# Transformer layer: multi-head attention, two normalizations and a gated feed-forward network

A Trainium2 kernel in raw Bass, and a series of changes to it. Each change is traced through the code, then its result is given.

Each engine runs its own program, and only semaphores order the engines against one another. TensorE projects q and k in eight jobs of 512 tokens; the Scalar, Vector and Pool engines split each result into three bf16 parts in `prt`, which SP stores to DRAM and reloads as the rows of `kx` and `qx`. Attention then runs 16 units in 4 trips, with scores and the products with `v_pad` on TensorE, `Exp` on the Scalar engine and a running split of the row maxima on Pool. After the first normalization the feed-forward stages go through `hf` (a ring of 4 tiles) into `hid` as three parts, with `part1`, `left1`, `part2` and `hid_ready` counting the steps of each tile. The `w3` sums land in PSUM, pass through the two slots of `z` for the second normalization, and leave through `xres`.

## The inputs

The reference program's inputs, by name, type and shape:

~~~text
L0_attn_x: float32 [2, 1024, 128]
L0_attn_wq: float32 [128, 128]
L0_attn_bq: float32 [128]
L0_attn_wk: float32 [128, 128]
L0_attn_bk: float32 [128]
L0_attn_wv: float32 [128, 128]
L0_attn_bv: float32 [128]
L0_attn_wo: float32 [128, 128]
L0_attn_bo: float32 [128]
L0_ffn_w1_w: float32 [512, 128]
L0_ffn_w1_s: float32 [512]
L0_ffn_w2_w: float32 [512, 128]
L0_ffn_w2_s: float32 [512]
L0_ffn_h1_w: float32 [512, 512]
L0_ffn_h1_s: float32 [512]
L0_ffn_h2_w: float32 [512, 512]
L0_ffn_h2_s: float32 [512]
L0_ffn_w3_w: float32 [128, 512]
L0_ffn_w3_s: float32 [128]
~~~

## The kernel

This version passes the check below. Parts that the changes do not touch are left out, as marked.

~~~python
from contextlib import ExitStack
import concourse.bass as bass
from concourse import mybir
ALU = mybir.AluOpType
ACT = mybir.ActivationFunctionType
AX = mybir.AxisListType
F32 = mybir.dt.float32
BF16 = mybir.dt.bfloat16
P = 128
B, L, D = 2, 1024, 128
H, DH = 16, 8
HID = 512
TOK = B * L
SCALE = 1.0 / H ** 0.5
EPS = 1e-5
C = 512
NC_ = TOK // C
HG = 4
NG = H // HG
G_ALL = B * NG
QC = L // C
U_ALL = G_ALL * QC
KT = L // P
PARTS = 3
ROWS = DH * PARTS * PARTS
MROWS = ROWS + PARTS
QT = C // P
TURNS = HG * QT
LEAD = 7
TSTEP = 5
PER = 4
STEPS = PER * KT
ITERS = U_ALL // PER
LOAD_INC = [16 * (PARTS + 1), 16 * PARTS]
STORE_INC = 16 * PARTS
MROW_INC = 16
MT = HID // P
TILES = C // P
ST_BANK = [0, 1, 7, 1]
MAX_BANK, PV_BANK, T_BANK = 2, 6, 7
JOB_BANKS = [0, 1, 6, 7]
WO_BANK, X1T_BANK, INEXACT_BANK = [2, 3, 6, 7], [5, 4, 6, 7], 4
GATE_BANK, GELU_BANK, W3_BANK = 0, 4, 0
SLICE = {"w1": 0, "w2": 1, "h1": 2, "h2": 2 + MT, "w3": 2 + 2 * MT}
SLICES = 3 + 2 * MT
WINDOWS = (2, 3, 4, 2)
FLAGGED = 8
ORDER = [("gate", 0), ("gate", 1), ("h1", 0), ("h1", 1), ("gate", 2), ("gate", 3)]
ORDER += [("h1", c) for c in (2, 3)] + [("h2", c) for c in range(NC_)]
RING = 4
MOVES = [(0, 0, 8), (1, 0, 6), (1, 6, 7), (1, 7, 8)]
MOVED = [16 * HG * NG, 16 * HG * (NG - 1), 16 * HG, 16 * HG]
PIECES = [(3, 0, 2), (3, 2, 4)]
DVE_JOBS = [0, 1, 3]
JOBS = [("k", 0), ("k", 1), ("q", 0), ("q", 1), ("k", 2), ("k", 3), ("q", 2), ("q", 3)]
def build(nc, xT, x, wqT, wkT, wvT, woT, bq, bk, bv, bo, w1T, w2T, h1T, h2T, w3T,
          w1s, w2s, h1s, h2s, w3s, k_dram, q_dram, den_dram, out):
    with ExitStack() as ctx:
        def sb(name, shape, dt=F32):
            return ctx.enter_context(nc.sbuf_tensor(name, shape, dt))
        def sem(name):
            return ctx.enter_context(nc.semaphore(name))
        xT_sb = sb("xT_sb", [P, TOK])
        xres = sb("xres", [P, TOK // P, D])
        wq_sb, wk_sb, wv_sb = (sb(f"w{n}_sb", [P, D]) for n in "qkv")
# ... lines 66 to 81 left out
        attn = arena[1][:, 0:2 * U_ALL * C].bitcast(F32).rearrange("p (u c) -> p u c", c=C)
        probs = arena[1][:, 2 * U_ALL * C:].bitcast(F32).rearrange("p (s h c) -> p s h c", s=2, h=HG)
        prt = sb("prt", [P, 2 * PARTS * TOK], BF16)
        part = {n: prt[:, a * PARTS * TOK:(a + 1) * PARTS * TOK].rearrange("p (i t) -> p i t", i=PARTS)
                for a, n in enumerate("qk")}
        den = prt[:, 0:2 * TOK].bitcast(F32)
        x1T = prt[:, 2 * TOK:5 * TOK].rearrange("p (i t) -> p i t", i=PARTS)
        gate = prt[:, 5 * TOK:6 * TOK].bitcast(F32).rearrange("p (s c) -> p s c", s=2)
        attn_c = xT_sb
        den_c = [sb(f"den_c{n}", [P, 16 * k]) for n, k in enumerate((8, 6, 1, 1))]
        v_sb = sb("v_sb", [P, G_ALL, KT, HG * DH])
        v_pad = sb("v_pad", [P, 2, KT, HG, 32])
        negmax = sb("negmax", [P, 2, TURNS])
        zeros = sb("zeros", [P, TURNS])
        mrest = sb("mrest", [P, TURNS])
        mpart = sb("mpart", [P, 2, P // TURNS, TURNS], BF16)
        mT = sb("mT", [P, 2, P], BF16)
        x1 = v_sb[:, :, :, :].rearrange("p g k e -> p (g k e)").rearrange("p (t d) -> p t d", d=D)
        hf = sb("hf", [P, RING, C])
# ... lines 101 to 109 left out
        veps, rstd, power = sb("veps", [P, 2, TILES]), sb("rstd", [P, 2, TILES]), sb("power", [P, TILES])
        ps = ctx.enter_context(nc.psum_tensor("ps", [P, 8, C], F32))
        ps_t = ps[:, T_BANK, :].bitcast(BF16)[:, 0:P]
        in_x = [sem(f"in_x{c}") for c in range(NC_)]
        in_k, in_q, in_v = sem("in_k"), sem("in_q"), sem("in_v")
        in_bk, in_bq = sem("in_bk"), sem("in_bq")
        in_mid = sem("in_mid")
        in_ffn = sem("in_ffn")
        zeros_set = sem("zeros_set")
        rows_set = sem("rows_set")
        ones_set = sem("ones_set")
        ident_ready = sem("ident_ready")
        job_done = sem("job_done")
        v_proj = sem("v_proj")
        proj_ready = sem("proj_ready")
        split_act = sem("split_act")
        split_dve = sem("split_dve")
        split_q0 = sem("split_q0")
        split_pool = sem("split_pool")
        v_ready = sem("v_ready")
        k_out = [sem(f"k_out{b}") for b in range(B)]
        q_out = [sem(f"q_out{c}") for c in range(NC_)]
        rows_in = [[sem(f"rows_in{s}{c}") for c in range(QC)] for s in range(2)]
        v_staged = sem("v_staged")
        max_scores = sem("max_scores")
        max_taken = sem("max_taken")
        msplit_step = sem("msplit_step")
# ... lines 137 to 165 left out
        x1_split = sem("x1_split")
        x1T_ready = sem("x1T_ready")
        tile_mm = sem("tile_mm")
        tile_act = sem("tile_act")
        gated = sem("gated")
        part1 = sem("part1")
        left1 = sem("left1")
        part2 = sem("part2")
        hid_ready = sem("hid_ready")
        w3_done = sem("w3_done")
        out_ready = sem("out_ready")
        out_in = sem("out_in")
        block = ctx.enter_context(nc.Block())
        @block.sync
        def _(sp):
            xT_c = xT.rearrange("p (c t) -> c p t", c=NC_)
            sp.dma_start(xT_sb[:, 0:C], xT_c[0]).then_inc(in_x[0], 16)
            sp.dma_start(bk_sb[:], bk).then_inc(in_bk, 16)
            sp.dma_start(xT_sb[:, C:2 * C], xT_c[1]).then_inc(in_x[1], 16)
# ... lines 185 to 189 left out
            def store_k(b, i):
                sp.dma_start(k_dram[i, :, b * NG:(b + 1) * NG].rearrange("d g h t -> (g h) d t"),
                             part["k"][:, i, b * L:(b + 1) * L]).then_inc(k_out[b], 16)
            def store_q(c, i):
                b, qc = c // QC, c % QC
                sp.dma_start(q_dram[i, :, qc, b * NG:(b + 1) * NG].rearrange("d g h t -> (g h) d t"),
                             part["q"][:, i, c * C:(c + 1) * C]).then_inc(q_out[c], 16)
            def load_k(g, slot):
                src = k_dram[:, :, bass.ds(g, 1)].rearrange("j d o h t -> o (j d) (h t)")
                sp.dma_start(kx[0:ROWS, slot].rearrange("r h t -> r (h t)"),
                             src.broadcast_to([PARTS, PARTS * DH, HG * L])).then_inc(rows_in[slot][0], 16)
            def load_q(g, slot, qc):
                for i in range(PARTS):
                    r = slice(DH * PARTS * i, DH * PARTS * (i + 1))
                    src = q_dram[i, :, qc, bass.ds(g, 1)].rearrange("d o h t -> o d (h t)")
                    sp.dma_start(qx[r, slot, qc].rearrange("r h t -> r (h t)"),
                                 src.broadcast_to([PARTS, DH, HG * C])).then_inc(rows_in[slot][qc], 16)
            def load_rows(g, slot):
                load_k(g, slot)
                load_q(g, slot, 0)
                load_q(g, slot, 1)
            def load_max(i, w):
                slot, qc = w // QC % 2, w % QC
                sp.wait_ge(max_copied, i * PER + w + 1)
                sp.dma_start(qx[ROWS:MROWS, slot, qc, :, :].rearrange("i h t -> i (h t)"),
                             mT[0:PARTS * TURNS, w % 2, :]).then_inc(mrow_in[w % 2], 16)
            sp.wait_ge(rows_set, 1)
            for i in range(PARTS):
                if i == 0:
                    sp.wait_ge(split_act, 2)
                else:
                    sp.wait_ge(split_dve, 4 + i)
                store_k(0, i)
            for i in range(PARTS):
                if i > 0:
                    sp.wait_ge(split_q0, 1 + i)
                else:
                    sp.wait_ge(split_act, 3)
                store_q(0, i)
            sp.wait_ge(k_out[0], STORE_INC)
            load_k(0, 0)
            sp.wait_ge(q_out[0], STORE_INC)
            load_q(0, 0, 0)
            sp.wait_ge(split_dve, 3 * 3)
            for i in range(PARTS):
                store_q(1, i)
            sp.wait_ge(q_out[1], STORE_INC)
            load_q(0, 0, 1)
            sp.wait_ge(rows_set, 2)
            load_rows(1, 1)
            load_max(0, 0)
            sp.wait_ge(split_pool, 2 * 3)
            for i in range(PARTS):
                store_k(1, i)
            for c in range(QC):
                sp.wait_ge(split_pool, (3 + c) * 3)
                for i in range(PARTS):
                    store_q(QC + c, i)
# ... lines 248 to 250 left out
            for dst, src in ((w_sb[:, SLICE["w1"], :], w1T), (w_sb[:, SLICE["w2"], :], w2T),
                             (w_sb[:, SLICE["h1"]:SLICE["h1"] + MT, :], h1T.rearrange("(k p) o -> p k o", p=P)),
                             (w_sb[:, SLICE["h2"]:SLICE["h2"] + MT, :], h2T.rearrange("(k p) o -> p k o", p=P)),
                             (w_sb[:, SLICE["w3"], :].rearrange("p (k o) -> p k o", k=MT),
                              w3T.rearrange("(k p) o -> p k o", p=P))):
                sp.dma_start(dst, src).then_inc(in_w, 16)
            with sp.Fori(0, ITERS - 1) as i:
                load_max(i, 1)
# ... lines 259 to 264 left out
                load_rows(i * 2 + 3, 1)
            sp.dma_start(xres[:], x.rearrange("(t p) d -> p t d", p=P)).then_inc(in_mid, 16)
            sp.dma_start(bo_bc[:], bo.partition_broadcast(P)).then_inc(in_mid, 16)
            sp.dma_start(wo_sb[:], woT).then_inc(in_mid, 16)
            for dst, src in ((s3_bc[:], w3s.partition_broadcast(P)),
                             (s_sb["w1s"][:], w1s), (s_sb["w2s"][:], w2s),
                             (s_sb["h1s"][:], h1s), (s_sb["h2s"][:], h2s)):
                sp.dma_start(dst, src).then_inc(in_ffn, 16)
            def gather(n):
                b, u0, u1 = MOVES[n]
                sp.wait_ge(unit_out, b * 8 + u1)
                for j in range(HG):
                    row = attn[32 * j + DH:32 * j + DH + 1, b * 8 + u0:b * 8 + u1, :]
                    sp.dma_start(den_c[n][32 * j:32 * j + 32, :],
                                 row.rearrange("o u c -> o (u c)").rearrange("o (x y) -> o x y", x=32))\
                      .then_inc(den_in[n], 16)
# ... lines 281 to 318 left out
            def store(n, c, t0, t1):
                sp.wait_ge(out_ready, n + 1)
                at = bass.ds(c * TILES + t0, t1 - t0)
                sp.dma_start(out_t[:, at, :], xres[:, at, :]).then_inc(out_in, 16)
# ... lines 323 to 328 left out
        def _(act):
            act.dma_start(wk_sb[:], wkT).then_inc(in_k, 16)
            act.dma_start(wq_sb[:], wqT).then_inc(in_q, 16)
            def warm(func):
                nc.scalar.activation(warmed[:], zeros[:, 0:1], func)
# ... lines 334 to 345 left out
            def exps(i, k, heads=range(HG)):
                for h in heads:
                    act.wait_ge(scores, i * (STEPS * HG) + k * HG + h + 1)
                    nc.scalar.activation(probs[:, k % 2, h, :], ps[:, ST_BANK[h], :], ACT.Exp,
                                         scale=SCALE).then_inc(exp_done, 1)
            attn_flat = arena[1][:, 0:2 * U_ALL * C].bitcast(F32)
            def copy_max(i, w):
                act.wait_ge(max_turned, i * PER + w + 1)
                nc.scalar.activation(mT[:, w % 2, :], ps_t, ACT.Copy).then_inc(max_copied, 1)
            def units(i, last):
                for k in range(STEPS):
                    if not (last and k == STEPS - 1):
                        exps(i, k + 1, (0, 1, 2))
                    if k % KT == KT - 1:
                        act.wait_ge(pv_done, i * STEPS + k + 1)
                        nc.scalar.activation(attn_flat[:, bass.ds(i * (PER * C) + k // KT * C, C)],
                                             ps[:, PV_BANK, :], ACT.Copy).then_inc(unit_out, 1)
                    if not (last and k == STEPS - 1):
                        exps(i, k + 1, (3,))
                    if k % KT == TSTEP and not (last and k // KT == PER - 1):
                        copy_max(i, k // KT + 1)
# ... lines 367 to 371 left out
            def first(order, name, c, m):
                at = order * MT + m
                act.wait_ge(tile_mm, at + 1)
                if name == "gate":
                    if c > 0 or m >= 2:
                        act.wait_ge(gated, c * MT + m - 1)
                    nc.scalar.activation(gate[:, m % 2, :], ps[:, GATE_BANK + 2 * (m % 2), :], ACT.Silu,
                                         scale=s_sb["w1s"][:, m:m + 1]).then_inc(tile_act, 1)
                else:
                    act.wait_ge(hid_ready, at - RING + 1)
                    nc.scalar.activation(hf[:, m % RING, :], ps[:, GELU_BANK + m % 2, :], ACT.Gelu,
                                         scale=s_sb[name + "s"][:, m:m + 1]).then_inc(tile_act, 1)
            def second(order, name, c, m):
                if name == "gate":
                    act.wait_ge(gated, c * MT + m + 1)
                else:
                    act.wait_ge(tile_act, order * MT + m + 1)
                nc.scalar.activation(hid[name == "h1"][:, 0, m, bass.ds(c * C, C)], hf[:, m % RING, :],
                                     ACT.Copy).then_inc(part1, 1)
            def third(order, name, c, m):
                act.wait_ge(left1, order * MT + m + 1)
                nc.scalar.activation(hid[name == "h1"][:, 1, m, bass.ds(c * C, C)], hf[:, m % RING, :],
                                     ACT.Copy).then_inc(part2, 1)
            def steps(tiles, arena_from=None):
                for n in range(len(tiles) + 2):
                    if n < len(tiles):
                        if n == arena_from:
                            for k in range(len(MOVES)):
                                act.wait_ge(moved[k], MOVED[k])
                                act.wait_ge(den_in[k], 64)
                        first(*tiles[n])
                    if 0 <= n - 1 < len(tiles):
                        second(*tiles[n - 1])
                    if n >= 2:
                        third(*tiles[n - 2])
                    if n + 1 < len(tiles) and tiles[n + 1][1] != tiles[n][1]:
                        warm(ACT.Silu if tiles[n + 1][1] == "gate" else ACT.Gelu)
            warm(ACT.Silu)
            act.wait_ge(in_ffn, 80)
            steps([(order, name, c, m) for order, (name, c) in enumerate(ORDER[0:6]) for m in range(MT)],
                  ORDER.index(("h1", 0)) * MT)
            warm(ACT.Gelu)
            with act.Fori(2, NC_) as c:
                steps([(c + 4, "h1", c, m) for m in range(MT)])
            with act.Fori(0, NC_) as c:
                steps([(c + 8, "h2", c, m) for m in range(MT)])
        @block.gpsimd
        def _(pool):
            nc.gpsimd.memset(zeros[:], 0.0).then_inc(zeros_set, 1)
            nc.gpsimd.memset(ones[:], 1.0).then_inc(ones_set, 1)
            none = zeros[:, 0:1].broadcast_to([P, C])
            def split(n, steps, done):
                name, c = JOBS[n]
                at = slice(c * C, (c + 1) * C)
                pool.wait_ge(split_act, n + 1)
                nc.gpsimd.tensor_tensor(proj[:, n, :], proj[:, n, :], part[name][:, 0, at],
                                        ALU.subtract).then_inc(steps, 1)
                pool.wait_ge(steps, done + 1)
                nc.gpsimd.tensor_tensor(part[name][:, 1, at], proj[:, n, :], none, ALU.add).then_inc(steps, 1)
                pool.wait_ge(steps, done + 2)
                nc.gpsimd.tensor_tensor(part[name][:, 2, at], proj[:, n, :], part[name][:, 1, at],
                                        ALU.subtract).then_inc(steps, 1)
            nc.gpsimd.memset(ident[:], 1.0).then_inc(ident_ready, 1)
            pool.wait_ge(ident_ready, 1)
            nc.gpsimd.affine_select(out=ident[:], in_=ident[:], compare_op=ALU.is_equal, fill=0.0, base=0,
                                    pattern=[[-1, P]], channel_multiplier=1).then_inc(ident_ready, 1)
            pool.wait_ge(ident_ready, 2)
            nc.gpsimd.tensor_copy(ident_bf[:], ident[:]).then_inc(ident_ready, 1)
            split(2, split_q0, 0)
            nc.gpsimd.memset(power[:], -0.5).then_inc(ones_set, 1)
            nc.gpsimd.memset(v_pad[:], 1.0).then_inc(ones_set, 1)
            nc.gpsimd.memset(mpart[:], 0.0).then_inc(ones_set, 1)
            pool.wait_ge(ones_set, 4)
            def stage_v(g, slot):
                nc.gpsimd.tensor_copy(
                    v_pad[:, slot, :, :, 0:DH],
                    v_sb[:, :, :, :].rearrange("p g k (h d) -> p (g k) h d", h=HG)[:, bass.ds(g * KT, KT), :, :]
                ).then_inc(v_staged, 1)
            def split_max(i, w):
                m, parts = negmax[:, w % 2, :], mpart[:, w % 2, :, :]
                done = i * (3 * PER) + 3 * w
                pool.wait_ge(max_taken, i * (PER * TURNS) + w * TURNS + TURNS)
                nc.gpsimd.tensor_tensor(parts[:, 0, :], m, zeros[:], ALU.add).then_inc(msplit_step, 1)
                pool.wait_ge(msplit_step, done + 1)
                nc.gpsimd.tensor_tensor(mrest[:], m, parts[:, 0, :], ALU.subtract).then_inc(msplit_step, 1)
                pool.wait_ge(msplit_step, done + 2)
                nc.gpsimd.tensor_tensor(parts[:, 1, :], mrest[:], zeros[:], ALU.add)\
                  .then_inc(msplit_step, 1)
                pool.wait_ge(msplit_step, done + 3)
                nc.gpsimd.tensor_tensor(parts[:, 2, :], mrest[:], parts[:, 1, :], ALU.subtract)\
                  .then_inc(max_split, 1)
            split(4, split_pool, 0)
            split(5, split_pool, 3)
            pool.wait_ge(v_ready, 2)
            stage_v(0, 0)
            stage_v(1, 1)
            split_max(0, 0)
            split(6, split_pool, 6)
            split(7, split_pool, 9)
            pool.wait_ge(v_ready, NC_)
            def split_w(n):
                w, first, second, third = w_sb[:, n, :], w_first[:, n, :], w_more[:, n, 0, :], w_more[:, n, 1, :]
                nc.gpsimd.tensor_tensor(first, w, none, ALU.add).then_inc(w_step, 1)
                pool.wait_ge(w_step, n * 4 + 1)
                nc.gpsimd.tensor_tensor(w_left[:], w, first, ALU.subtract).then_inc(w_step, 1)
                pool.wait_ge(w_step, n * 4 + 2)
                nc.gpsimd.tensor_tensor(second, w_left[:], none, ALU.add).then_inc(w_step, 1)
                pool.wait_ge(w_step, n * 4 + 3)
                nc.gpsimd.tensor_tensor(third, w_left[:], second, ALU.subtract).then_inc(w_step, 1)
                pool.wait_ge(w_step, n * 4 + 4)
            with pool.Fori(0, ITERS - 1) as i:
                split_max(i, 1)
                split_max(i, 2)
                pool.wait_ge(pv_done, i * STEPS + STEPS // 2)
                stage_v(i * 2 + 2, 0)
                split_max(i, 3)
                split_max(i, 4)
                pool.wait_ge(pv_done, i * STEPS + STEPS)
                stage_v(i * 2 + 3, 1)
            def rstds(n, slot, k):
                pool.wait_ge(var_ready, n + 1)
                nc.gpsimd.tensor_scalar(veps[:, slot, 0:k], mv[:, slot, 0:k, 1], EPS, None, ALU.add)\
                  .then_inc(pow_step, 1)
                pool.wait_ge(pow_step, n + 1)
                nc.gpsimd.tensor_tensor(rstd[:, slot, 0:k], veps[:, slot, 0:k], power[:, 0:k], ALU.pow)\
                  .then_inc(rstd_ready, 1)
            def third_x1(c):
                pool.wait_ge(x1_split, 3 * c + 3)
                nc.gpsimd.tensor_tensor(x1T[:, 2, c * C:(c + 1) * C], xr[:, c % 2, :],
                                        x1T[:, 1, c * C:(c + 1) * C], ALU.subtract).then_inc(x1T_ready, 1)
            def thirds(order, name, c):
                dst = hid[name == "h1"]
                for m in range(MT):
                    pool.wait_ge(part2, order * MT + m + 1)
                    nc.gpsimd.tensor_tensor(dst[:, 2, m, bass.ds(c * C, C)], hf[:, m % RING, :],
                                            dst[:, 1, m, bass.ds(c * C, C)], ALU.subtract)\
                      .then_inc(hid_ready, 1)
            pool.wait_ge(in_w, 80)
            for w in range(PER):
                if w > 0:
                    split_max(ITERS - 1, w)
                if w == 1:
                    pool.wait_ge(in_mid, 48)
                    nc.gpsimd.tensor_tensor(xres[:], xres[:],
                                            bo_bc[:, :].unsqueeze(1).broadcast_to([P, TOK // P, D]),
# ... lines 517 to 528 left out
            third_x1(2)
            third_x1(3)
            thirds(3, "h1", 1)
            thirds(4, "gate", 2)
            thirds(5, "gate", 3)
            with pool.Fori(2, NC_) as c:
                thirds(c + 4, "h1", c)
            thirds(8, "h2", 0)
            for c in range(1, NC_):
                thirds(c + 8, "h2", c)
                rstds(c + (NC_ - 1), 0, TILES)
            for n, (c, t0, t1) in enumerate(PIECES):
                rstds(n + 2 * NC_ - 1, 1 - n % 2, t1 - t0)
        @block.vector
        def _(dve):
            nc.vector.memset(kx[64:MROWS, 0, :, :], 1.0).then_inc(rows_set, 1)
            def split(n):
                name, c = JOBS[n]
                at = slice(c * C, (c + 1) * C)
                done = 3 * DVE_JOBS.index(n)
                dve.wait_ge(split_act, n + 1)
                nc.vector.tensor_tensor(proj[:, n, :], proj[:, n, :], part[name][:, 0, at],
                                        ALU.subtract).then_inc(split_dve, 1)
                dve.wait_ge(split_dve, done + 1)
                nc.vector.tensor_copy(part[name][:, 1, at], proj[:, n, :]).then_inc(split_dve, 1)
                dve.wait_ge(split_dve, done + 2)
                nc.vector.tensor_tensor(part[name][:, 2, at], proj[:, n, :], part[name][:, 1, at],
                                        ALU.subtract).then_inc(split_dve, 1)
            for n in DVE_JOBS:
                split(n)
            nc.vector.memset(kx[64:MROWS, 1, :, :], 1.0).then_inc(rows_set, 1)
            dve.wait_ge(in_v, 32)
            for c in range(NC_):
                dve.wait_ge(v_proj, c + 1)
                b, k0 = c // (NC_ // B), (c % (NC_ // B)) * TILES
                nc.vector.tensor_tensor(
                    v_sb[:, b * NG:(b + 1) * NG, k0:k0 + TILES, :],
                    ps[:, MAX_BANK + c, :].rearrange("p (t g e) -> p g t e", t=TILES, g=NG),
                    bv_bc[:, :].rearrange("p (g e) -> p g e", g=NG).unsqueeze(2)
                    .broadcast_to([P, NG, TILES, HG * DH]),
# ... lines 569 to 583 left out
            def invert(n):
                dve.wait_ge(den_in[n], 64)
                nc.vector.reciprocal(den_c[n][:], den_c[n][:]).then_inc(den_ready, 1)
            def norm(c):
                if c == 0:
                    dve.wait_ge(den_back[0], 16 * NG)
                    dve.wait_ge(moved[0], MOVED[0])
                if c == QC:
                    dve.wait_ge(den_back[1], 16 * (NG - 1))
                    dve.wait_ge(moved[1], MOVED[1])
                if c >= QC:
                    dve.wait_ge(den_back[c], 16)
                    dve.wait_ge(moved[c], MOVED[c])
                at = slice(c * C, (c + 1) * C)
                nc.vector.tensor_tensor(attn_c[:, at], attn_c[:, at], den[:, at], ALU.mult)\
                  .then_inc(chunk_normed, 1)
            def flag(n0, n1):
                dve.wait_ge(w_step, 4 * n1)
                nc.vector.tensor_scalar(nonzero[:, 0:n1 - n0, :], w_more[:, n0:n1, 0, :], 0.0, None,
                                        ALU.not_equal).then_inc(flagged, 1)
            def statistics(n, slot, psum, add, scaled=False):
                tiles = add.shape[1]
                zc = z[:, slot, 0:tiles]
                psum = psum.rearrange("p (t d) -> p t d", t=tiles)
                if scaled:
                    nc.vector.tensor_tensor(zc, psum, s3_bc[:, :].unsqueeze(1).broadcast_to([P, tiles, D]),
                                            ALU.mult).then_inc(z_step, 1)
                    dve.wait_ge(z_step, n - (NC_ - 1))
                nc.vector.tensor_tensor(zc, zc if scaled else psum, add, ALU.add).then_inc(z_ready, 1)
                dve.wait_ge(z_ready, n + 1)
                for t in range(tiles):
                    ins = nc.vector.bn_stats(stats[:, t, :], zc[:, t, :])
                ins.then_inc(stats_ready, 1)
                dve.wait_ge(stats_ready, n + 1)
                for t in range(tiles):
                    ins = nc.vector.bn_aggr(mv[:, slot, t, :], stats[:, t, :])
                ins.then_inc(var_ready, 1)
            def normalize(n, slot, dst):
                dve.wait_ge(rstd_ready, n + 1)
                for t in range(dst.shape[1]):
                    ins = nc.vector.tensor_scalar(dst[:, t, :], z[:, slot, t, :], mv[:, slot, t, 0:1],
                                                  rstd[:, slot, t:t + 1], ALU.subtract, ALU.mult)
                return ins
# ... lines 627 to 633 left out
            def first_apply(c):
                if c == 0:
                    dve.wait_ge(v_staged, G_ALL)
                normalize(c, c % 2, x1[:, c * TILES:(c + 1) * TILES, :]).then_inc(x1_ready, 1)
# ... lines 638 to 647 left out
            def gate_tile(order, c, m):
                at = order * MT + m
                dve.wait_ge(tile_act, at + 1)
                if order > 0:
                    dve.wait_ge(hid_ready, at - RING + 1)
                nc.vector.scalar_tensor_tensor(
                    out=hf[:, m % RING, :], in0=ps[:, GATE_BANK + 2 * (m % 2) + 1, :],
                    scalar=s_sb["w2s"][:, m:m + 1], in1=gate[:, m % 2, :],
                    op0=ALU.mult, op1=ALU.mult).then_inc(gated, 1)
            def leave(order, name, c, m):
                dve.wait_ge(part1, order * MT + m + 1)
                nc.vector.tensor_tensor(hf[:, m % RING, :], hf[:, m % RING, :],
                                        hid[name == "h1"][:, 0, m, bass.ds(c * C, C)], ALU.subtract)\
                  .then_inc(left1, 1)
            def steps(chunks, between={}):
                tiles = [(order, name, c, m) for order, name, c in chunks for m in range(MT)]
                for n in range(len(tiles) + 1):
                    if n < len(tiles):
                        order, name, c, m = tiles[n]
                        if name == "gate":
                            gate_tile(order, c, m)
                    if n > 0:
                        leave(*tiles[n - 1])
                    if n in between:
                        between[n]()
# ... lines 673 to 690 left out
            dve.wait_ge(flagged, 3)
            nc.vector.tensor_scalar(inexact[:], any_more[:], 0.0, None, ALU.is_gt).then_inc(inexact_set, 1)
            first_apply(1)
            split_x1(0)
# ... lines 695 to 700 left out
            first_stats(3)
            first_apply(2)
            first_apply(3)
            steps([(2, "h1", 0)])
            split_x1(2)
            split_x1(3)
            steps([(3, "h1", 1), (4, "gate", 2), (5, "gate", 3)])
            with dve.Fori(2, NC_) as c:
                steps([(c + 4, "h1", c)])
            def last_norm(n, slot, bank, c, t0, t1):
                dve.wait_ge(w3_done, n + 1)
                at = bass.ds(c * TILES + t0, t1 - t0)
                statistics(n + NC_, slot, ps[:, bank, 0:(t1 - t0) * P], x1[:, at, :], True)
                normalize(n + NC_, slot, xres[:, at, :]).then_inc(out_ready, 1)
            steps([(8, "h2", 0)])
            for c in range(1, NC_):
                steps([(c + 8, "h2", c)])
                last_norm(c - 1, 0, W3_BANK, c - 1, 0, TILES)
            for n, (c, t0, t1) in enumerate(PIECES):
                last_norm(n + NC_ - 1, 1 - n % 2, W3_BANK + 1 + n, c, t0, t1)
        @block.tensor
        def _(pe):
            for n, (name, c) in enumerate(JOBS):
                pe.wait_ge(in_x[c], 16)
                if n == 0:
                    pe.wait_ge(in_k, 16)
                if n == 2:
                    pe.wait_ge(in_q, 16)
                if n >= 4:
                    pe.wait_ge(proj_ready, n - 3)
                nc.tensor.matmul(ps[:, JOB_BANKS[n % 4], :], (wq_sb if name == "q" else wk_sb)[:],
                                 xT_sb[:, c * C:(c + 1) * C], start=True, stop=True).then_inc(job_done, 1)
                if n == 3:
                    pe.wait_ge(in_v, 32)
                    for c in range(NC_):
                        pe.wait_ge(in_x[c], 16)
                        for t in range(TILES):
                            ins = nc.tensor.matmul(ps[:, MAX_BANK + c, t * P:(t + 1) * P],
                                                   xT_sb[:, c * C + t * P:c * C + (t + 1) * P], wv_sb[:],
                                                   start=True, stop=True)
                        ins.then_inc(v_proj, 1)
            def turn(i, t, half):
                slot, qc, h, q = t // (QC * TURNS) % 2, t // TURNS % QC, t % TURNS // QT, t % QT
# ... lines 744 to 752 left out
                if half == 1:
                    ins.then_inc(max_scores, 1)
            def turn_max(i, w):
                pe.wait_ge(max_split, i * PER + w + 1)
                if w > 0:
                    pe.wait_ge(exp_done, i * (STEPS * HG) + ((w - 1) * KT + TSTEP + 1) * HG + 3)
                nc.tensor.transpose(ps_t, mpart[:, w % 2, :, :].rearrange("p i t -> p (i t)"), ident_bf[:])\
                  .then_inc(max_turned, 1)
# ... lines 761 to 772 left out
            def product(i, k):
                w, kt = k // KT, k % KT
                if kt == 0 and w % QC == 0:
                    pe.wait_ge(v_staged, i * (PER // QC) + w // QC + 1)
                pe.wait_ge(exp_done, i * (STEPS * HG) + k * HG + HG)
                for h in range(HG):
                    ins = nc.tensor.matmul(ps[32 * h:32 * h + 32, PV_BANK, :], v_pad[:, w // QC, kt, h, :],
                                           probs[:, k % 2, h, :], start=(kt == 0), stop=(kt == KT - 1),
                                           tile_position=(0, 32 * h))
                ins.then_inc(pv_done, 1)
            pe.wait_ge(v_ready, NC_)
            def busy(n):
                for _ in range(n):
                    nc.tensor.matmul(ps[:, PV_BANK, :], part["k"][:, 0, 0:P], part["k"][:, 0, 0:C],
                                     start=True, stop=True)
# ... lines 788 to 816 left out
            def turn_x1(c):
# ... lines 818 to 820 left out
                for t in range(TILES):
                    ins = nc.tensor.transpose(ps[:, X1T_BANK[c], t * P:(t + 1) * P],
                                              x1[:, c * TILES + t, :], ident[:])
                ins.then_inc(x1_turned, 1)
            def count(n0, n1):
                pe.wait_ge(flagged, 1 if n0 == 0 else 2)
                for n in range(n0, n1):
                    ins = nc.tensor.matmul(ps[0:1, INEXACT_BANK, :], ones[:], nonzero[:, n - n0, :],
                                           start=(n == 0), stop=(n == SLICES - 1))
                ins.then_inc(counted, 1)
            BEHIND = {STEPS - 9: (out_proj, 0), STEPS - 8: (out_proj, 1),
                      STEPS - 7: (count, 0, FLAGGED), STEPS - 5: (count, FLAGGED, SLICES),
                      STEPS - 4: (turn_x1, 0), STEPS - 2: (turn_x1, 1)}
            def units(i, last):
                for k in range(STEPS):
                    more = not (last and k == STEPS - 1)
                    t = TURNS + LEAD + 2 * k
                    end = PER * TURNS if last else 2 * PER * TURNS
                    for h in (0, 1, 2):
                        if more:
                            score(i, k + 1, h, last)
                    product(i, k)
                    if t < end:
                        turn(i, t, 0)
                    if more:
                        score(i, k + 1, 3)
                    if t < end:
                        turn(i, t, 1)
                    if t + 1 < end:
                        turn(i, t + 1, 0)
                        turn(i, t + 1, 1)
                    if k % KT == TSTEP and not (last and k // KT == PER - 1):
                        turn_max(i, k // KT + 1)
                    if last and k in BEHIND:
                        stage, *of = BEHIND[k]
                        stage(*of)
            with pe.Fori(0, ITERS - 1) as i:
                units(i, False)
            units(ITERS - 1, True)
            pe.wait_ge(inexact_set, 1)
            more_parts = pe.value_load(inexact[0:1, 0:1], min_val=0, max_val=1)
            def product_sum(dst, ks, operands):
                def product(a, j, k, start, stop):
                    stationary, moving = operands(a, j, k)
                    return nc.tensor.matmul(dst, stationary, moving, start=start, stop=stop)
                for k in range(ks):
                    for j in range(PARTS):
                        if (k, j) != (ks - 1, PARTS - 1):
                            product(0, j, k, k + j == 0, False)
                with pe.If(more_parts > 0):
                    for a in range(1, PARTS):
                        for k in range(ks):
                            for j in range(PARTS):
                                product(a, j, k, False, False)
                return product(0, PARTS - 1, ks - 1, False, True)
            def weight(a, n, cols):
                return w_first[:, n, cols] if a == 0 else w_more[:, n, a - 1, cols]
            def gate_tile(c, m):
                if c > 0 or m >= 2:
                    pe.wait_ge(gated, c * MT + m - 1)
                cols, at = slice(m * P, (m + 1) * P), slice(c * C, (c + 1) * C)
                for n, name in enumerate(("w1", "w2")):
                    ins = product_sum(ps[:, GATE_BANK + 2 * (m % 2) + n, :], 1,
                                      lambda a, j, k: (weight(a, SLICE[name], cols), x1T[:, j, at]))
                ins.then_inc(tile_mm, 1)
            def gelu_tile(order, name, c, m):
                cols, src = slice(m * P, (m + 1) * P), hid[name == "h2"]
                pe.wait_ge(tile_act, order * MT + m - 1)
                product_sum(ps[:, GELU_BANK + m % 2, :], MT,
                            lambda a, j, k: (weight(a, SLICE[name] + k, cols), src[:, j, k, bass.ds(c * C, C)]))\
                    .then_inc(tile_mm, 1)
            for c in (0, 1):
                pe.wait_ge(x1T_ready, c + 1)
                for m in range(MT):
                    gate_tile(c, m)
            for c, stages in ((0, {1: (out_proj, 2), 2: (out_proj, 3)}), (1, {0: (turn_x1, 2), 1: (turn_x1, 3)})):
                pe.wait_ge(hid_ready, c * MT + MT)
                for m in range(MT):
                    gelu_tile(c + 2, "h1", c, m)
# ... lines 900 to 906 left out
            with pe.Fori(2, NC_) as c:
                pe.wait_ge(hid_ready, c * MT + 3 * MT)
                for m in range(MT):
                    gelu_tile(c + 4, "h1", c, m)
            def h2_chunk(c):
                pe.wait_ge(hid_ready, c * MT + 5 * MT)
                for m in range(MT):
                    gelu_tile(c + 8, "h2", c, m)
            def w3_products(c, bank, t0, t1):
                pe.wait_ge(hid_ready, c * MT + 9 * MT)
                for t in range(t0, t1):
                    at = bass.ds(c * C + t * P, P)
                    ins = product_sum(ps[:, bank, (t - t0) * P:(t - t0 + 1) * P], MT,
                                      lambda a, j, k: (hid[0][:, j, k, at],
                                                       weight(a, SLICE["w3"], slice(k * D, (k + 1) * D))))
                ins.then_inc(w3_done, 1)
            h2_chunk(0)
            h2_chunk(1)
            w3_products(0, W3_BANK, 0, TILES)
            with pe.Fori(2, NC_) as c:
                h2_chunk(c)
                pe.wait_ge(z_step, c - 1)
                w3_products(c - 1, W3_BANK, 0, TILES)
            for n, (c, t0, t1) in enumerate(PIECES):
                w3_products(c, W3_BANK + 1 + n, t0, t1)
def kernel(L0_attn_x, L0_attn_wq, L0_attn_bq, L0_attn_wk, L0_attn_bk, L0_attn_wv, L0_attn_bv,
           L0_attn_wo, L0_attn_bo, L0_ffn_w1_w, L0_ffn_w1_s, L0_ffn_w2_w, L0_ffn_w2_s,
           L0_ffn_h1_w, L0_ffn_h1_s, L0_ffn_h2_w, L0_ffn_h2_s, L0_ffn_w3_w, L0_ffn_w3_s):
    import numpy as np
    import concourse.bacc as bacc
    from concourse.bass_utils import run_bass_kernel_spmd
    def columns(v, n):
        return np.ascontiguousarray(np.asarray(v).reshape(n, -1).T)
    def turned(w):
        return np.ascontiguousarray(np.asarray(w).T)
    x = np.ascontiguousarray(np.asarray(L0_attn_x).reshape(TOK, D))
    arrays = {
        "xT": turned(x), "x": x,
        "wqT": turned(L0_attn_wq), "wkT": turned(L0_attn_wk), "wvT": turned(L0_attn_wv),
        "woT": turned(L0_attn_wo),
        "bq": columns(L0_attn_bq, 1), "bk": columns(L0_attn_bk, 1),
        "bv": np.ascontiguousarray(L0_attn_bv), "bo": np.ascontiguousarray(L0_attn_bo),
        "w1T": turned(L0_ffn_w1_w), "w2T": turned(L0_ffn_w2_w),
        "h1T": turned(L0_ffn_h1_w), "h2T": turned(L0_ffn_h2_w), "w3T": turned(L0_ffn_w3_w),
        "w1s": columns(L0_ffn_w1_s, MT), "w2s": columns(L0_ffn_w2_s, MT),
        "h1s": columns(L0_ffn_h1_s, MT), "h2s": columns(L0_ffn_h2_s, MT),
        "w3s": np.ascontiguousarray(L0_ffn_w3_s),
    }
    nc = bacc.Bacc("TRN2", target_bir_lowering=False, num_devices=1)
    args = {n: nc.dram_tensor(f"in_{n}", a.shape, F32, kind="ExternalInput").ap() for n, a in arrays.items()}
    k_dram = nc.dram_tensor("parts_k", (PARTS, DH, G_ALL, HG, L), BF16, kind="Internal").ap()
    q_dram = nc.dram_tensor("parts_q", (PARTS, DH, QC, G_ALL, HG, C), BF16, kind="Internal").ap()
    den_dram = nc.dram_tensor("den", (B, HG, NG, L), F32, kind="Internal").ap()
    out = nc.dram_tensor("out", (TOK, D), F32, kind="ExternalOutput").ap()
    build(nc, k_dram=k_dram, q_dram=q_dram, den_dram=den_dram, out=out, **args)
    r = run_bass_kernel_spmd(nc, [{f"in_{n}": a for n, a in arrays.items()}], core_ids=[0])
    return r.results[0]["out"].reshape(B, L, D)
~~~

## The check

Each version is built for the chip and then run in the instruction-level simulator with its race detector on. The run must end, and the outputs must be finite and agree with the reference within bounds. A version can fail by a data race (a PSUM bank conflict among them), a semaphore race, a deadlock, NaN or inf, wrong values, a read of memory that it has not written, or a refusal by the build. The simulator fills memory that was never written with NaN and refuses most reads of bytes that still belong to an earlier tile.

## Change 1, to the kernel above

~~~diff
--- before.py
+++ after.py
@@ -172,6 +172,8 @@
         left1 = sem("left1")
         part2 = sem("part2")
         hid_ready = sem("hid_ready")
+        last_step = sem("last_step")
+        last_ready = sem("last_ready")
         w3_done = sem("w3_done")
         out_ready = sem("out_ready")
         out_in = sem("out_in")
@@ -413,8 +415,14 @@
             warm(ACT.Gelu)
             with act.Fori(2, NC_) as c:
                 steps([(c + 4, "h1", c, m) for m in range(MT)])
-            with act.Fori(0, NC_) as c:
+            with act.Fori(0, NC_ - 1) as c:
                 steps([(c + 8, "h2", c, m) for m in range(MT)])
+            last = (len(ORDER) - 1, "h2", NC_ - 1)
+            for m in range(MT):
+                first(*last, m)
+                second(*last, m)
+                if m > 0:
+                    third(*last, m - 1)
         @block.gpsimd
         def _(pool):
             nc.gpsimd.memset(zeros[:], 0.0).then_inc(zeros_set, 1)
@@ -499,9 +507,9 @@
                 pool.wait_ge(x1_split, 3 * c + 3)
                 nc.gpsimd.tensor_tensor(x1T[:, 2, c * C:(c + 1) * C], xr[:, c % 2, :],
                                         x1T[:, 1, c * C:(c + 1) * C], ALU.subtract).then_inc(x1T_ready, 1)
-            def thirds(order, name, c):
+            def thirds(order, name, c, tiles=MT):
                 dst = hid[name == "h1"]
-                for m in range(MT):
+                for m in range(tiles):
                     pool.wait_ge(part2, order * MT + m + 1)
                     nc.gpsimd.tensor_tensor(dst[:, 2, m, bass.ds(c * C, C)], hf[:, m % RING, :],
                                             dst[:, 1, m, bass.ds(c * C, C)], ALU.subtract)\
@@ -535,10 +543,10 @@
                 thirds(c + 4, "h1", c)
             thirds(8, "h2", 0)
             for c in range(1, NC_):
-                thirds(c + 8, "h2", c)
-                rstds(c + (NC_ - 1), 0, TILES)
+                thirds(c + 8, "h2", c, MT if c < NC_ - 1 else MT - 1)
+                rstds(c + (NC_ - 1), (c - 1) % 2, TILES)
             for n, (c, t0, t1) in enumerate(PIECES):
-                rstds(n + 2 * NC_ - 1, 1 - n % 2, t1 - t0)
+                rstds(n + 2 * NC_ - 1, 1 - n, t1 - t0)
         @block.vector
         def _(dve):
             nc.vector.memset(kx[64:MROWS, 0, :, :], 1.0).then_inc(rows_set, 1)
@@ -707,17 +715,34 @@
             steps([(3, "h1", 1), (4, "gate", 2), (5, "gate", 3)])
             with dve.Fori(2, NC_) as c:
                 steps([(c + 4, "h1", c)])
-            def last_norm(n, slot, bank, c, t0, t1):
+            pieces = [(c, 0, TILES, W3_BANK + (c + 1) % 2, c % 2) for c in range(NC_ - 1)]
+            pieces += [(c, t0, t1, W3_BANK + 2 + n, 1 - n) for n, (c, t0, t1) in enumerate(PIECES)]
+            def last_stats(n):
+                c, t0, t1, bank, slot = pieces[n]
                 dve.wait_ge(w3_done, n + 1)
-                at = bass.ds(c * TILES + t0, t1 - t0)
-                statistics(n + NC_, slot, ps[:, bank, 0:(t1 - t0) * P], x1[:, at, :], True)
-                normalize(n + NC_, slot, xres[:, at, :]).then_inc(out_ready, 1)
+                statistics(n + NC_, slot, ps[:, bank, 0:(t1 - t0) * P],
+                           x1[:, c * TILES + t0:c * TILES + t1, :], True)
+            def last_apply(n):
+                c, t0, t1, bank, slot = pieces[n]
+                normalize(n + NC_, slot, xres[:, c * TILES + t0:c * TILES + t1, :]).then_inc(out_ready, 1)
             steps([(8, "h2", 0)])
-            for c in range(1, NC_):
+            for c in (1, 2):
                 steps([(c + 8, "h2", c)])
-                last_norm(c - 1, 0, W3_BANK, c - 1, 0, TILES)
-            for n, (c, t0, t1) in enumerate(PIECES):
-                last_norm(n + NC_ - 1, 1 - n % 2, W3_BANK + 1 + n, c, t0, t1)
+                last_stats(c - 1)
+                last_apply(c - 1)
+            steps([(11, "h2", 3)])
+            at = slice((NC_ - 1) * C, NC_ * C)
+            dve.wait_ge(left1, len(ORDER) * MT)
+            nc.vector.tensor_copy(hid[0][:, 1, MT - 1, at], hf[:, (MT - 1) % RING, :]).then_inc(last_step, 1)
+            dve.wait_ge(last_step, 1)
+            nc.vector.tensor_tensor(hid[0][:, 2, MT - 1, at], hf[:, (MT - 1) % RING, :],
+                                    hid[0][:, 1, MT - 1, at], ALU.subtract).then_inc(last_ready, 1)
+            last_stats(2)
+            last_stats(3)
+            last_apply(2)
+            last_stats(4)
+            last_apply(3)
+            last_apply(4)
         @block.tensor
         def _(pe):
             for n, (name, c) in enumerate(JOBS):
@@ -913,22 +938,22 @@
                 for m in range(MT):
                     gelu_tile(c + 8, "h2", c, m)
             def w3_products(c, bank, t0, t1):
-                pe.wait_ge(hid_ready, c * MT + 9 * MT)
+                pe.wait_ge(hid_ready, min((c + 9) * MT, len(ORDER) * MT - 1))
                 for t in range(t0, t1):
-                    at = bass.ds(c * C + t * P, P)
+                    at = slice(c * C + t * P, c * C + (t + 1) * P)
                     ins = product_sum(ps[:, bank, (t - t0) * P:(t - t0 + 1) * P], MT,
                                       lambda a, j, k: (hid[0][:, j, k, at],
                                                        weight(a, SLICE["w3"], slice(k * D, (k + 1) * D))))
                 ins.then_inc(w3_done, 1)
             h2_chunk(0)
-            h2_chunk(1)
-            w3_products(0, W3_BANK, 0, TILES)
-            with pe.Fori(2, NC_) as c:
+            for c in range(1, NC_):
                 h2_chunk(c)
-                pe.wait_ge(z_step, c - 1)
-                w3_products(c - 1, W3_BANK, 0, TILES)
+                if c >= 3:
+                    pe.wait_ge(z_step, c - 2)
+                w3_products(c - 1, W3_BANK + c % 2, 0, TILES)
+            pe.wait_ge(last_ready, 1)
             for n, (c, t0, t1) in enumerate(PIECES):
-                w3_products(c, W3_BANK + 1 + n, t0, t1)
+                w3_products(c, W3_BANK + 2 + n, t0, t1)
 def kernel(L0_attn_x, L0_attn_wq, L0_attn_bq, L0_attn_wk, L0_attn_bk, L0_attn_wv, L0_attn_bv,
            L0_attn_wo, L0_attn_bo, L0_ffn_w1_w, L0_ffn_w1_s, L0_ffn_w2_w, L0_ffn_w2_s,
            L0_ffn_h1_w, L0_ffn_h1_s, L0_ffn_h2_w, L0_ffn_h2_s, L0_ffn_w3_w, L0_ffn_w3_s):
~~~

The change moves the last `h2` tile's remaining parts to the Vector engine, alternates the `w3` banks, and interleaves `last_stats` with `last_apply` over the final pieces. Two things are to be checked: whether `hid_ready` and `last_ready` together cover every part of `hid[0]` that the final `w3_products` calls read, and whether `last_apply(2)` has finished reading `z` slot 0 before `last_stats(4)` overwrites it.

`ORDER` has 12 entries, which makes 48 tiles. Pool's `thirds` takes three tiles of the last chunk, so `hid_ready` ends at 47, the value that `min((c + 9) * MT, len(ORDER) * MT - 1)` gives for chunk 3. For tile 3 the Vector engine's `leave` waits for `part1` at 48, which covers part 0. It then writes parts 1 and 2 and raises `last_ready`. All of `hid[0]` is covered.

`pieces` gives the slots 0, 1, 0, 1, 0. `last_apply(2)` issues four reads of `z[:, 0, t, :]`, and only the fourth raises `out_ready`. `last_stats(4)` follows with a wait for `w3_done` at 5 and a write of `z[:, 0, 0:2]`. TensorE reaches that count through `hid_ready`, `tile_act`, `z_step` and `last_ready`, none of which depends on `last_apply(2)`. The newest Vector completion awaited is the `bn_stats` counted by `stats_ready` in `last_stats(3)`. The Trainium skill's page "VectorE: DVE Perf Modes" calls the pipeline flush after a Vector instruction a start-to-start gap and not a data-visibility fence; queue order is not awaited completion, so this write races with the first two of the four reads.

Verdict: it fails with a data race.

Result: the version failed with a data race.

~~~text
RaceCondition: Single-core race (core 0)
WRITE(z) without proper synchronization with prior op READ(z) which is DVE instruction #458, but this WRITE is only synchronized with DVE instructions through #455.
Prior Instruction I-2933 : DVE TensorScalarPtr wait:S[rstd_ready]>=7 out=[dt.float32@xres_set+1024:[[2048, 128], [1, 128]]] in=[dt.float32@z_set:[[1024, 128], [1, 128]], dt.float32@mv_set:[[16, 128], [1, 1]], dt.float32@rstd_set:[[8, 128], [1, 1]]] op0=AluOpType.subtract reverse0=False op1=AluOpType.mult reverse1=False apply_transpose=False is_tensor_scalar_addr=False is_scalar_tensor_tensor=False is_tensor_tensor_scan=False negate_second_output=False 
[cut]
~~~

## Change 2, to the kernel above

~~~diff
--- before.py
+++ after.py
@@ -172,6 +172,8 @@
         left1 = sem("left1")
         part2 = sem("part2")
         hid_ready = sem("hid_ready")
+        last_step = sem("last_step")
+        last_ready = sem("last_ready")
         w3_done = sem("w3_done")
         out_ready = sem("out_ready")
         out_in = sem("out_in")
@@ -413,8 +415,14 @@
             warm(ACT.Gelu)
             with act.Fori(2, NC_) as c:
                 steps([(c + 4, "h1", c, m) for m in range(MT)])
-            with act.Fori(0, NC_) as c:
+            with act.Fori(0, NC_ - 1) as c:
                 steps([(c + 8, "h2", c, m) for m in range(MT)])
+            last = (len(ORDER) - 1, "h2", NC_ - 1)
+            for m in range(MT):
+                first(*last, m)
+                second(*last, m)
+                if m > 0:
+                    third(*last, m - 1)
         @block.gpsimd
         def _(pool):
             nc.gpsimd.memset(zeros[:], 0.0).then_inc(zeros_set, 1)
@@ -499,9 +507,9 @@
                 pool.wait_ge(x1_split, 3 * c + 3)
                 nc.gpsimd.tensor_tensor(x1T[:, 2, c * C:(c + 1) * C], xr[:, c % 2, :],
                                         x1T[:, 1, c * C:(c + 1) * C], ALU.subtract).then_inc(x1T_ready, 1)
-            def thirds(order, name, c):
+            def thirds(order, name, c, tiles=MT):
                 dst = hid[name == "h1"]
-                for m in range(MT):
+                for m in range(tiles):
                     pool.wait_ge(part2, order * MT + m + 1)
                     nc.gpsimd.tensor_tensor(dst[:, 2, m, bass.ds(c * C, C)], hf[:, m % RING, :],
                                             dst[:, 1, m, bass.ds(c * C, C)], ALU.subtract)\
@@ -535,10 +543,10 @@
                 thirds(c + 4, "h1", c)
             thirds(8, "h2", 0)
             for c in range(1, NC_):
-                thirds(c + 8, "h2", c)
-                rstds(c + (NC_ - 1), 0, TILES)
+                thirds(c + 8, "h2", c, MT if c < NC_ - 1 else MT - 1)
+                rstds(c + (NC_ - 1), (c - 1) % 2, TILES)
             for n, (c, t0, t1) in enumerate(PIECES):
-                rstds(n + 2 * NC_ - 1, 1 - n % 2, t1 - t0)
+                rstds(n + 2 * NC_ - 1, 1 - n, t1 - t0)
         @block.vector
         def _(dve):
             nc.vector.memset(kx[64:MROWS, 0, :, :], 1.0).then_inc(rows_set, 1)
@@ -707,17 +715,35 @@
             steps([(3, "h1", 1), (4, "gate", 2), (5, "gate", 3)])
             with dve.Fori(2, NC_) as c:
                 steps([(c + 4, "h1", c)])
-            def last_norm(n, slot, bank, c, t0, t1):
+            pieces = [(c, 0, TILES, W3_BANK + (c + 1) % 2, c % 2) for c in range(NC_ - 1)]
+            pieces += [(c, t0, t1, W3_BANK + 2 + n, 1 - n) for n, (c, t0, t1) in enumerate(PIECES)]
+            def last_stats(n):
+                c, t0, t1, bank, slot = pieces[n]
                 dve.wait_ge(w3_done, n + 1)
-                at = bass.ds(c * TILES + t0, t1 - t0)
-                statistics(n + NC_, slot, ps[:, bank, 0:(t1 - t0) * P], x1[:, at, :], True)
-                normalize(n + NC_, slot, xres[:, at, :]).then_inc(out_ready, 1)
+                statistics(n + NC_, slot, ps[:, bank, 0:(t1 - t0) * P],
+                           x1[:, c * TILES + t0:c * TILES + t1, :], True)
+            def last_apply(n):
+                c, t0, t1, bank, slot = pieces[n]
+                normalize(n + NC_, slot, xres[:, c * TILES + t0:c * TILES + t1, :]).then_inc(out_ready, 1)
             steps([(8, "h2", 0)])
-            for c in range(1, NC_):
+            for c in (1, 2):
                 steps([(c + 8, "h2", c)])
-                last_norm(c - 1, 0, W3_BANK, c - 1, 0, TILES)
-            for n, (c, t0, t1) in enumerate(PIECES):
-                last_norm(n + NC_ - 1, 1 - n % 2, W3_BANK + 1 + n, c, t0, t1)
+                last_stats(c - 1)
+                last_apply(c - 1)
+            steps([(11, "h2", 3)])
+            at = slice((NC_ - 1) * C, NC_ * C)
+            dve.wait_ge(left1, len(ORDER) * MT)
+            nc.vector.tensor_copy(hid[0][:, 1, MT - 1, at], hf[:, (MT - 1) % RING, :]).then_inc(last_step, 1)
+            dve.wait_ge(last_step, 1)
+            nc.vector.tensor_tensor(hid[0][:, 2, MT - 1, at], hf[:, (MT - 1) % RING, :],
+                                    hid[0][:, 1, MT - 1, at], ALU.subtract).then_inc(last_ready, 1)
+            last_stats(2)
+            last_stats(3)
+            last_apply(2)
+            dve.wait_ge(out_ready, 3)
+            last_stats(4)
+            last_apply(3)
+            last_apply(4)
         @block.tensor
         def _(pe):
             for n, (name, c) in enumerate(JOBS):
@@ -913,22 +939,22 @@
                 for m in range(MT):
                     gelu_tile(c + 8, "h2", c, m)
             def w3_products(c, bank, t0, t1):
-                pe.wait_ge(hid_ready, c * MT + 9 * MT)
+                pe.wait_ge(hid_ready, min((c + 9) * MT, len(ORDER) * MT - 1))
                 for t in range(t0, t1):
-                    at = bass.ds(c * C + t * P, P)
+                    at = slice(c * C + t * P, c * C + (t + 1) * P)
                     ins = product_sum(ps[:, bank, (t - t0) * P:(t - t0 + 1) * P], MT,
                                       lambda a, j, k: (hid[0][:, j, k, at],
                                                        weight(a, SLICE["w3"], slice(k * D, (k + 1) * D))))
                 ins.then_inc(w3_done, 1)
             h2_chunk(0)
-            h2_chunk(1)
-            w3_products(0, W3_BANK, 0, TILES)
-            with pe.Fori(2, NC_) as c:
+            for c in range(1, NC_):
                 h2_chunk(c)
-                pe.wait_ge(z_step, c - 1)
-                w3_products(c - 1, W3_BANK, 0, TILES)
+                if c >= 3:
+                    pe.wait_ge(z_step, c - 2)
+                w3_products(c - 1, W3_BANK + c % 2, 0, TILES)
+            pe.wait_ge(last_ready, 1)
             for n, (c, t0, t1) in enumerate(PIECES):
-                w3_products(c, W3_BANK + 1 + n, t0, t1)
+                w3_products(c, W3_BANK + 2 + n, t0, t1)
 def kernel(L0_attn_x, L0_attn_wq, L0_attn_bq, L0_attn_wk, L0_attn_bk, L0_attn_wv, L0_attn_bv,
            L0_attn_wo, L0_attn_bo, L0_ffn_w1_w, L0_ffn_w1_s, L0_ffn_w2_w, L0_ffn_w2_s,
            L0_ffn_h1_w, L0_ffn_h1_s, L0_ffn_h2_w, L0_ffn_h2_s, L0_ffn_w3_w, L0_ffn_w3_s):
~~~

The change gives the last `h2` tile's remaining parts to the Vector engine, alternates the `w3` banks, and interleaves `last_stats` with `last_apply`, with an `out_ready` wait before `last_stats(4)`. Two things are to be checked: whether `out_ready` at 3 means that `last_apply(2)` has finished with slot 0, and whether `hid_ready` and `last_ready` cover all of `hid[0]` that the final `w3_products` calls read.

`out_ready` is raised only by `last_apply`, once per call, on the last `tensor_scalar` of that call. Before `dve.wait_ge(out_ready, 3)` come `last_apply(0)`, `last_apply(1)` and `last_apply(2)`, so 3 means that the fourth read of `z[:, 0, t, :]` has completed. VectorE takes its instructions from a strict FIFO queue, so the three reads in front of it are done too. Then `last_stats(4)` may write slot 0. The wait closes no circle: `last_apply(2)` needs `rstd_ready` at 7, which rests on `var_ready` at 7 from `last_stats(2)`. Pool's slots 0, 1, 0, 1, 0 match `pieces`.

`hid_ready` ends at 47, because Pool leaves out one of 48 tiles, and `min((c + 9) * MT, len(ORDER) * MT - 1)` waits for 47 on chunk 3. For tile 3, `leave` waits for `part1` at 48, so part 0 is written; the Vector engine then writes parts 1 and 2 and raises `last_ready`, which TensorE awaits. Bank 1 is reused for chunk 2 after `z_step` reaches 1, when chunk 0 has been read.

Verdict: it passes the check.

Result: the version passed the check.

## Change 3, on top of change 2

~~~diff
--- before.py
+++ after.py
@@ -51,7 +51,7 @@
 MOVES = [(0, 0, 8), (1, 0, 6), (1, 6, 7), (1, 7, 8)]
 MOVED = [16 * HG * NG, 16 * HG * (NG - 1), 16 * HG, 16 * HG]
 PIECES = [(3, 0, 2), (3, 2, 4)]
-DVE_JOBS = [0, 1, 3]
+DVE_JOBS = [0, 1, 2]
 JOBS = [("k", 0), ("k", 1), ("q", 0), ("q", 1), ("k", 2), ("k", 3), ("q", 2), ("q", 3)]
 def build(nc, xT, x, wqT, wkT, wvT, woT, bq, bk, bv, bo, w1T, w2T, h1T, h2T, w3T,
           w1s, w2s, h1s, h2s, w3s, k_dram, q_dram, den_dram, out):
@@ -116,7 +116,7 @@
         in_mid = sem("in_mid")
         in_ffn = sem("in_ffn")
         zeros_set = sem("zeros_set")
-        rows_set = sem("rows_set")
+        rows_set = [sem(f"rows_set{s}") for s in range(2)]
         ones_set = sem("ones_set")
         ident_ready = sem("ident_ready")
         job_done = sem("job_done")
@@ -124,7 +124,7 @@
         proj_ready = sem("proj_ready")
         split_act = sem("split_act")
         split_dve = sem("split_dve")
-        split_q0 = sem("split_q0")
+        split_q1 = sem("split_q1")
         split_pool = sem("split_pool")
         v_ready = sem("v_ready")
         k_out = [sem(f"k_out{b}") for b in range(B)]
@@ -215,7 +215,7 @@
                 sp.wait_ge(max_copied, i * PER + w + 1)
                 sp.dma_start(qx[ROWS:MROWS, slot, qc, :, :].rearrange("i h t -> i (h t)"),
                              mT[0:PARTS * TURNS, w % 2, :]).then_inc(mrow_in[w % 2], 16)
-            sp.wait_ge(rows_set, 1)
+            sp.wait_ge(rows_set[0], 1)
             for i in range(PARTS):
                 if i == 0:
                     sp.wait_ge(split_act, 2)
@@ -223,21 +223,21 @@
                     sp.wait_ge(split_dve, 4 + i)
                 store_k(0, i)
             for i in range(PARTS):
-                if i > 0:
-                    sp.wait_ge(split_q0, 1 + i)
+                if i == 0:
+                    sp.wait_ge(split_act, 3)
                 else:
-                    sp.wait_ge(split_act, 3)
+                    sp.wait_ge(split_dve, 7 + i)
                 store_q(0, i)
             sp.wait_ge(k_out[0], STORE_INC)
             load_k(0, 0)
             sp.wait_ge(q_out[0], STORE_INC)
             load_q(0, 0, 0)
-            sp.wait_ge(split_dve, 3 * 3)
+            sp.wait_ge(split_q1, 3)
             for i in range(PARTS):
                 store_q(1, i)
             sp.wait_ge(q_out[1], STORE_INC)
             load_q(0, 0, 1)
-            sp.wait_ge(rows_set, 2)
+            sp.wait_ge(rows_set[1], 1)
             load_rows(1, 1)
             load_max(0, 0)
             sp.wait_ge(split_pool, 2 * 3)
@@ -445,7 +445,10 @@
                                     pattern=[[-1, P]], channel_multiplier=1).then_inc(ident_ready, 1)
             pool.wait_ge(ident_ready, 2)
             nc.gpsimd.tensor_copy(ident_bf[:], ident[:]).then_inc(ident_ready, 1)
-            split(2, split_q0, 0)
+            split(3, split_q1, 0)
+            pool.wait_ge(split_q1, 3)
+            nc.gpsimd.memset(kx[64:MROWS, 1, :, :], 1.0).then_inc(rows_set[1], 1)
+            pool.wait_ge(rows_set[1], 1)
             nc.gpsimd.memset(power[:], -0.5).then_inc(ones_set, 1)
             nc.gpsimd.memset(v_pad[:], 1.0).then_inc(ones_set, 1)
             nc.gpsimd.memset(mpart[:], 0.0).then_inc(ones_set, 1)
@@ -549,7 +552,7 @@
                 rstds(n + 2 * NC_ - 1, 1 - n, t1 - t0)
         @block.vector
         def _(dve):
-            nc.vector.memset(kx[64:MROWS, 0, :, :], 1.0).then_inc(rows_set, 1)
+            nc.vector.memset(kx[64:MROWS, 0, :, :], 1.0).then_inc(rows_set[0], 1)
             def split(n):
                 name, c = JOBS[n]
                 at = slice(c * C, (c + 1) * C)
@@ -564,7 +567,6 @@
                                         ALU.subtract).then_inc(split_dve, 1)
             for n in DVE_JOBS:
                 split(n)
-            nc.vector.memset(kx[64:MROWS, 1, :, :], 1.0).then_inc(rows_set, 1)
             dve.wait_ge(in_v, 32)
             for c in range(NC_):
                 dve.wait_ge(v_proj, c + 1)
~~~

The change swaps q jobs 2 and 3 between the Vector engine and Pool, moves the `kx` slot 1 memset to Pool, and gives each slot its own `rows_set` semaphore. Two things are to be checked: whether the `split_dve` and `split_q1` counts before each `store_q` match the parts it sends, and whether Pool's memset of `kx` slot 1 is complete before `load_rows(1, 1)` writes there.

In the Vector engine's `split`, job 2 has `done` equal to 6, so counts 7, 8 and 9 are its subtraction, part 1 and part 2. SP waits for `7 + i`, which is 8 for part 1 and 9 for part 2 of q chunk 0; part 0 waits for `split_act` at 3. Pool's `split(3, split_q1, 0)` counts 1, 2 and 3, and SP awaits 3 before it sends any part of q chunk 1. Pool passed `split_act` at 4 before its first count, so part 0 is covered as well. Each job has one splitter: 0 to 2 on the Vector engine, 3 to 7 on Pool.

Pool's memset covers rows 64 to 74 of `kx` slot 1, and its completion raises `rows_set[1]`. SP waits for that count just before `load_rows(1, 1)`, whose `load_k` overwrites rows 0 to 71 and leaves 72 to 74 at 1.0. Each `rows_set` semaphore has a single raiser, so a count of 1 names its slot. Before the memset Pool waits for `ident_ready`, `split_act` at 4 and its own `split_q1`, and none of these needs an SP step that follows SP's wait, so that wait closes no circle.

Verdict: it passes the check.

Result: the version passed the check.
